# A change to a kernel

A Trainium2 kernel in raw Bass. Each change is traced through the code before it is run; then its result is given, and at the end why.

## The inputs

From the reference program:

~~~python
kernel_name = 'mk_cond_resid_d4_seqx_r2_8e56ab'
~~~

The reference program's inputs, by name, type and shape:

~~~text
x: float32 [2, 2048, 512]
cond_1024: float32 [2, 512]
L0_cond_W1: float32 [512, 512]
L0_cond_b1: float32 [512]
L0_cond_W2: float32 [512, 512]
L0_cond_b2: float32 [512]
L1_cond_Wx: float32 [512, 512]
L1_cond_Wh: float32 [512, 512]
L1_cond_b: float32 [512]
L2_cond_W_router: float32 [8, 1024]
L2_cond_router_bias: float32 [8]
L2_cond_s_w1: float32 [2, 1024, 512]
L2_cond_s_w3: float32 [2, 1024, 512]
L2_cond_s_w2: float32 [2, 512, 1024]
L2_cond_r_w1: float32 [8, 512, 512]
L2_cond_r_w2: float32 [8, 512, 512]
L3_cond_W: float32 [512, 1024]
L3_cond_b: float32 [512]
L3_cond_alpha: float32 [512]
~~~

## The kernel

This version passes the check below. Parts that the changes do not touch are left out, as marked.

~~~python
from contextlib import ExitStack
import numpy as np
import concourse.bass as bass
from concourse import mybir
ALU = mybir.AluOpType
ACT = mybir.ActivationFunctionType
AX = mybir.AxisListType
F32 = mybir.dt.float32
F32R = mybir.dt.float32r
F16 = mybir.dt.float16
I32 = mybir.dt.int32
P = 128
BATCH, TIME, D = 2, 2048, 512
KD = D // P
SEGS = 32
STEPS = TIME // SEGS
LANES = SEGS * BATCH
TOKENS = BATCH * TIME
CHUNK_STEPS = 4
CW = CHUNK_STEPS * LANES
CHUNKS = TOKENS // CW
TOL = 2.0 ** -19
EXPERTS = 8
GW = 512
def wait_alone(eng, semaphore, value, least):
    if not isinstance(value, int):
        eng.compute_val(value)
    eng.wait_ge(semaphore, least)
    eng.wait_ge(semaphore, value)
def scan_layer(nc, name, src, x_in, x_out, cond, ident, ones, warm, rough, leaky, parts, gate=None, ready=None):
# ... lines 31 to 35 left out
    CHECK_LINKS, MARKS = 4, 4
    with ExitStack() as ctx:
        sb = lambda n, s, d=F32: ctx.enter_context(nc.sbuf_tensor(f"{name}_{n}", s, d))
        sems = []
        def sem(n):
            sems.append(nc.alloc_semaphore(name=f"{name}_{n}"))
            return sems[-1]
        psum = lambda n, s: ctx.enter_context(nc.psum_tensor(f"{name}_{n}", s, F32))
        if gate:
# ... lines 45 to 48 left out
            xo = [gate["xres"][:, i] for i in range(2)]
# ... lines 50 to 54 left out
        else:
            xs, x_hi, x_lo, hist, xo = (ready[n] for n in ("xs", "x_hi", "x_lo", "hist", "xo"))
            wr_hi, wr_lo, wx_hi, wx_lo, b2, inv_scale, decay = (ready[n] for n in ("wr_hi", "wr_lo", "wx_hi", "wx_lo", "b2", "inv_scale", "decay"))
        mx = sb("mx", [P, 4])
        h_hi = sb("h_hi", [P, KD, LANES + BATCH], F16) if gate else ready["h_hi"]
        h_lo = sb("h_lo", [P, KD, LANES + BATCH], F16)
        e_prev, e_diff = sb("e_prev", [P, KD, LANES - BATCH]), sb("e_diff", [P, KD, LANES - BATCH])
        running = sb("running", [1, 1], I32)
        acc = [psum(f"acc{i}", [P, KD, CW]) for i in range(2)]
        pm = psum("pm", [P, 512]) if gate else ready["pm"]
        if leaky:
            hd, ones16, x_scale = ready["hd"], ready["ones16"], ready["x_scale"]
            gt, gz, arg = sb("gt", [P, KD, LANES]), sb("gz", [P, KD, LANES]), sb("arg", [P, KD, LANES])
        if gate:
            w1, w2 = sb("w1", [P, KD, D]), sb("w2", [P, KD, D])
            wrt, b12 = sb("wrt", [P, KD, EXPERTS]), sb("b12", [P, 2, KD])
            pre, sig, hid = (sb(n, [P, KD, BATCH]) for n in ("pre", "sig", "hid"))
            gate2 = sb("gate2", [P, KD, BATCH])
            pg = [psum(f"pg{i}", [P, 512]) for i in range(3)]
            cond_in, ident_in, w1_in, w2_in, small_in = sem("cond_in"), sem("ident_in"), sem("w1_in"), sem("w2_in"), sem("small_in")
            row_mm, row_out, g_mm, lt_mm, lt_out = (sem(n) for n in ("row_mm", "row_out", "g_mm", "lt_mm", "lt_out"))
            pre_done, sig_done, hid_done, gate_done = (sem(n) for n in ("pre_done", "sig_done", "hid_done", "gate_done"))
            grow, xmax = sb("grow", [BATCH, D]), sb("xmax", [P, CHUNKS, CHUNK_STEPS])
            mxs, top, diag = sb("mxs", [P, 4]), sb("top", [4, 1]), sb("diag", [4, 4])
            lt2, sel = sb("lt2", [BATCH, EXPERTS]), sb("sel", [BATCH, P])
            inv, scl, fac = gate["inv"], gate["scl"], gate["fac"]
            s_chain, s_hop = sem("s_chain"), sem("s_hop")
            x_scaled = sem("x_scaled")
            raw = [b[:].rearrange("p (k n) -> p k n", k=KD) for b in gate["stage"]]
            raw_in, summed_up = [sem("raw_in0"), sem("raw_in1")], sem("summed_up")
        wr_in, wx_in, b_in = sem("wr_in"), sem("wx_in"), sem("b_in")
        x_loaded = [sem(f"x_loaded{i}") for i in range(CHUNKS // 2)] if gate else ready["x_loaded"]
        zeroed, w_chain, w_mm = sem("zeroed"), sem("w_chain"), sem("w_mm")
        wr_hi_ready, wx_hi_ready, wr_ready, wx_ready = sem("wr_hi_ready"), sem("wx_hi_ready"), sem("wr_ready"), sem("wx_ready")
        b_ready, bias_set, marked, h0_ready = sem("b_ready"), sem("bias_set"), sem("marked"), sem("h0_ready")
        x_hi_ready, x_ready, bulk_done = sem("x_hi_ready"), sem("x_ready"), sem("bulk_done")
        pre_ready, g_ready, gz_ready, arg_ready = sem("pre_ready"), sem("g_ready"), sem("gz_ready"), sem("arg_ready")
        hi_ready, lo_ready, h32_ready, hd_ready = sem("hi_ready"), sem("lo_ready"), sem("h32_ready"), sem("hd_ready")
# ... lines 93 to 114 stand in the diff
                chunk(i, (i + WARM) % 2, SKIP + i, None, None, (SKIP + i + 2) % CHUNKS)
        def full_chunks(eng, r, chunk):
            o0, u0 = (r - 1) * CHUNKS, (r - 1) * (CHUNKS // 2)
            q0 = o0 + WARM
            chunk(q0, 0, 0, o0, u0, 2)
            with eng.Fori(0, 6) as i:
                chunk(q0 + i * 2 + 1, 1, i * 2 + 1, o0 + i * 2 + 1, u0 + i, i * 2 + 3)
                chunk(q0 + i * 2 + 2, 0, i * 2 + 2, o0 + i * 2 + 2, u0 + i + 1, i * 2 + 4)
            chunk(q0 + 13, 1, 13, o0 + 13, u0 + 6, 15)
            chunk(q0 + 14, 0, 14, o0 + 14, u0 + 7, None)
            chunk(q0 + 15, 1, 15, o0 + 15, u0 + 7, None)
        summing = [False]
        is_first = lambda c, j: isinstance(c, int) and c == 0 and j == 0
        rough_chunk = lambda q: isinstance(q, int) and q < ROUGH
        first_fine = lambda q: gate is not None and isinstance(q, int) and q == ROUGH
        is_end = lambda c, o: o is not None and isinstance(c, int) and c == CHUNKS - 1
        xs_chunk = lambda c: xs[:, bass.ds(c, 1)].rearrange("p o k n -> p (o k) n")
        quarter = lambda c, j: xs[:, bass.ds(c, 1), j, :].rearrange("p o n -> p (o n)")
        with nc.Block() as block:
            @block.sync
            def _(sp):
                for s in (hi_ready, lo_ready, h32_ready):
                    sp.sem_inc(s, parts)
                sp.sem_inc(hd_ready, 1)
                for s in stored:
                    sp.sem_inc(s, 16)
                sp.sem_inc(summed, 2)
                if gate:
                    sp.dma_start(cond[:], gate["cond"]).then_inc(cond_in, 16)
                    sp.dma_start(w1[:], gate["w1"]).then_inc(w1_in, 16)
                    sp.dma_start(ident[:], gate["ident"]).then_inc(ident_in, 16)
                    sp.dma_start(wraw[:, 0], src["wr"]).then_inc(wr_in, 16)
                    sp.dma_start(ones[:], gate["ones"]).then_inc(ident_in, 16)
                    sp.dma_start(b12[:, 0, :], gate["b1"]).then_inc(small_in, 16)
# ... lines 149 to 153 left out
                    sp.dma_start(bias[:], src["b"]).then_inc(b_in, 16)
                    sp.dma_start(wraw[:, 1], src["wx"]).then_inc(wx_in, 16)
                else:
                    ready["last_store"](sp)
                for i in range(CHUNKS // 2):
                    c = (SKIP - SKIP % 2 + 2 * i) % CHUNKS
                    if gate or c // 2 not in ready["loaded"]:
                        if not gate:
                            sp.wait_ge(*ready["stored"])
# ... lines 163 to 166 left out
                def store(q, p, c, o, u, ahead):
                    sp.wait_ge(summed, o + 3)
                    sp.dma_start(x_out[bass.ds(c, 1)].rearrange("o p k n -> p (o k) n"), xo[p]).then_inc(stored[p], 16)
                    if summing[0] and not isinstance(c, int):
                        wait_alone(sp, summed_up, c, 1)
                        sp.dma_start(raw[p], gate["norms"][bass.ds(c + 1, 1)].rearrange("o p r n -> p (o r) n")).then_inc(raw_in[p], 16)
                def full_round(r):
                    summing[0] = gate is not None and isinstance(r, int)
                    full_chunks(sp, r, store)
                    if summing[0]:
                        for i in range(2):
                            sp.wait_ge(raw_in[i], 16 * (1 + (CHUNKS - 4) // 2))
                    if leaky or not isinstance(r, int):
                        for p in range(2):
                            wait_alone(sp, stored[p], r * (CHUNKS // 2) * 16 + 16, 16)
                over_rounds(sp, lambda: None, full_round)
            @block.gpsimd
            def _(pool):
# ... lines 185 to 188 left out
            def _(pe):
# ... lines 190 to 193 left out
                def gate_turns():
                    for m in range(KD):
                        mm = nc.tensor.matmul(pg[1][:, BATCH * m:BATCH * m + BATCH], grow[:, m * P:(m + 1) * P], ident[0:BATCH, 0:BATCH], start=True, stop=True)
                    mm.then_inc(g_mm, 1)
                def mark():
                    zeros = h_lo[:].rearrange("p k n -> p (k n)")
                    for again in range(MARKS):
# ... lines 201 to 204 left out
                if gate:
# ... lines 206 to 209 left out
                    gate_rows(cond, w1)
# ... lines 211 to 214 left out
                    nc.tensor.matmul(pm[0:1, 0:P], mx[:, 2:3], ident[:], start=True, stop=True).then_inc(w_mm, 1)
                    pe.wait_ge(w_chain, 2)
                    nc.tensor.matmul(pm[:, P:P + 1], ones[0:1, :], mx[0:1, 3:4], start=True, stop=True).then_inc(w_mm, 1)
                    pe.wait_ge(small_in, 80)
                    for k in range(KD):
                        mm = nc.tensor.matmul(pg[2][0:BATCH, 0:EXPERTS], cond[:, k, :], wrt[:, k, :], start=(k == 0), stop=(k == KD - 1))
# ... lines 221 to 249 left out
                def chunk(q, p, c, o, u, ahead):
                    rough = rough_chunk(q)
                    for j in range(CHUNK_STEPS):
# ... lines 253 to 286 left out
                        if summing[0] and isinstance(c, int) and (c, j) == (14, 0):
                            pe.wait_ge(s_chain, 5)
                            nc.tensor.matmul(pm[0:4, P:2 * P], mxs[:, 0:4], ident[:], start=True, stop=True).then_inc(s_hop, 1)
                        if summing[0] and isinstance(c, int) and (c, j) == (14, 2):
                            pe.wait_ge(s_chain, 7)
                            nc.tensor.matmul(pm[:, 2 * P:2 * P + 4], ones[:], diag[:], start=True, stop=True).then_inc(s_hop, 1)
# ... lines 293 to 301 left out
                def full_round(r):
                    summing[0] = gate is not None and isinstance(r, int)
                    if not isinstance(r, int):
                        for m in range(KD):
                            bulk((r - 1) * CHUNKS + WARM, 0, m, False)
                    full_chunks(pe, r, chunk)
                    pe.wait_ge(check, (r - 1) * CHECK_LINKS + 2)
                    nc.tensor.matmul(pm[0:1, 0:P], mx[:, 0:1], ident[:], start=True, stop=True).then_inc(check_row, 1)
                over_rounds(pe, warm_round, full_round)
            @block.scalar
            def _(act):
# ... lines 313 to 387 left out
                def full_round(r):
                    if not isinstance(r, int):
                        q0 = (r - 1) * CHUNKS + WARM
                        wait_alone(act, bulk_done, q0, WARM)
                        for i in range(2):
                            for k in range(KD):
                                split(q0 + i, i, i, k)
                    full_chunks(act, r, chunk)
                over_rounds(act, warm_round, full_round)
            @block.vector
            def _(dve):
# ... lines 399 to 426 left out
                def shared_scales(c, j):
# ... lines 428 to 435 left out
                    elif (c, j) == (14, 1):
                        dve.wait_ge(s_hop, 1)
                        tied_s(lambda: nc.vector.tensor_reduce(top[:], pm[0:4, P:2 * P], AX.X, ALU.max),
                               lambda: nc.vector.tensor_scalar(diag[:], ident[0:4, 0:4], top[:, 0:1], None, ALU.mult))
# ... lines 440 to 451 left out
                    elif (c, j) == (15, 1):
                        nc.vector.tensor_copy(gate["ident16"][:], ident[:])
# ... lines 454 to 473 left out
                else:
                    dve.sem_inc(x_ready, KD)
                    ready["last_sum"]()
                dve.wait_ge(zeroed, 2 if gate else 1)
                if gate:
                    link(nc.vector.tensor_copy(h_hi[:, :, 0:BATCH], cond[:]))
                nc.vector.tensor_tensor(h_lo[:, :, 0:BATCH], cond[:], h_hi[:, :, 0:BATCH], ALU.subtract).then_inc(h0_ready, 1)
# ... lines 481 to 491 left out
                def chunk(q, p, c, o, u, ahead):
                    for j in range(CHUNK_STEPS):
# ... lines 494 to 521 left out
                        if o is not None:
                            if j == 0:
                                wait_alone(dve, stored[p], (u + 1) * 16, 16)
# ... lines 525 to 531 left out
                        if summing[0]:
# ... lines 533 to 539 left out
                        if summing[0] and not isinstance(c, int):
# ... lines 541 to 551 left out
                                    scale_x((SKIP + 4 + i // KD) % CHUNKS, i % KD)
                turn = [1, 0]
                def tied(ins):
                    turn[1] += 1
                    ins.then_inc(check, 1)
                    dve.wait_ge(check, (turn[0] - 1) * CHECK_LINKS + turn[1])
                def warm_round():
                    if gate:
                        for k in range(KD):
                            low(0, WARM % 2, SKIP, k)
                        assert (WARM - 1) * CHUNK_STEPS * 3 == (CHUNKS - 4) * KD
                        for i in range(1, 3):
                            for k in range(KD):
                                scale_x((SKIP + i) % CHUNKS, k)
                        dve.wait_ge(wr_hi_ready, 1)
                        dve.wait_ge(lt_mm, 2)
                        nc.vector.tensor_copy(gate["lt"][:], pg[2][:, EXPERTS:2 * EXPERTS])
                        dve.wait_ge(wx_hi_ready, 1)
                        nc.vector.scalar_tensor_tensor(wx_lo[:], wraw[:, 1], scale[:, 0:1], wx_hi[:], ALU.mult, ALU.subtract).then_inc(wx_ready, 1)
                    for k in range(KD):
                        low(1, (1 + WARM) % 2, SKIP + 1, k)
                    warm_chunks(chunk)
                    nc.vector.tensor_copy(e_prev[:], hist[1][:, :, CW - LANES:CW - BATCH])
                def full_round(r):
                    summing[0] = gate is not None and isinstance(r, int)
                    if summing[0]:
                        dve.wait_ge(x_scaled, CHUNKS * KD)
                    if not isinstance(r, int):
                        for i in range(2):
                            for k in range(KD):
                                low((r - 1) * CHUNKS + WARM + i, i, i, k)
                    turn[:] = [r, 0]
                    full_chunks(dve, r, chunk)
                    nc.vector.tensor_copy(e_prev[:], hist[1][:, :, CW - LANES:CW - BATCH])
                    dve.wait_ge(check_row, r)
# ... lines 587 to 593 stand in the diff
MATRIX = KD * D
RBASE = 2 * MATRIX
EBASE = HID * 2 * TILE
ARENA = RBASE + 2 * EXPERTS * 2 * MATRIX
SLOT_TILES = (2 * TOKENS + EXPERTS * (P - 1)) // P
SLOTS = SLOT_TILES * P
TILES = TOKENS // P
GROUP_TILES = GW // P
NORMS_S, NORMS_R = 12, 16
PART_GROUPS = 4
ORDER = ((7, 0, 1, 2), (3, 4, 5, 6))
RETURNS = (1, 2, 0, 7)
EARLY = ((4, 8), (5, 9), (0, 10), (1, 10), (2, 11), (3, 11), (7, 12))
ROUGH_CHUNK, ROUGH_STEPS, ROUGH_AT = 2, 28, 35
LISTED = 8
LISTS = 2 * TILES // LISTED
SCALED = 18
X2_STORED = 16 + 16 * (CHUNKS // 2)
Y_STORED = [16 * ((SLOT_TILES + 1 - i) // 2) for i in range(2)]
ROWS_RING = 4
LEAD = 2
def matrix_end(b):
    last = RBASE + (b + 1) * 2 * MATRIX - 1
    return last // (2 * TILE) if last < EBASE else None
def row_ring(keep, t):
    half = t % ROWS_RING
    return keep[("xh", "xl")[half // 2]][0][:, half % 2].rearrange("p k n -> p (k n)")
def next_scan(nc, keep, base):
    at = [base]
    def put(n, dims, dtype, words):
        t = nc.alloc_sbuf_tensor_at(f"leaky_{n}", dims, dtype, offset=at[0])
        at[0] += words * (2 if dtype == F16 else 4)
        return t
    lane = lambda n, dtype: [put(f"{n}{i}", [P, KD, CW], dtype, KD * CW) for i in range(2)]
    xs = put("xs", [P, CHUNKS, KD, CW], F32, CHUNKS * KD * CW)
    x_hi, x_lo, hist, xo = lane("x_hi", F16), lane("x_lo", F16), lane("hist", F32), [t[:] for t in lane("xo", F32)]
    assert at[0] <= base + 2 * EBASE
    at[0] = base + 2 * EBASE
    at[0] += 4 * (2 * KD * CW + 4 * D)
    wr_hi, wr_lo = (put(n, [P, KD, D], F16, MATRIX) for n in ("wr_hi", "wr_lo"))
    wx_hi, wx_lo = (put(n, [P, KD, D], F16, MATRIX) for n in ("wx_hi", "wx_lo"))
    assert at[0] <= base + 2 * ARENA
    return {"xs": xs, "x_hi": x_hi, "x_lo": x_lo, "hist": hist, "xo": xo, "wr_hi": wr_hi, "wr_lo": wr_lo, "wx_hi": wx_hi, "wx_lo": wx_lo,
            "b2": keep["b2"], "x_scale": keep["lk_px"], "inv_scale": keep["lk_inv"], "decay": keep["decay"], "x_loaded": keep["lk_loaded"], "loaded": [g for g, _ in EARLY],
            "pm": keep["p2"][0], "stored": (keep["stored"][(PART_GROUPS - 1 + 1) % 2], 16 * PART_GROUPS), **rough_state(keep["stage"])}
# ... lines 639 to 649 left out
def shared_part(nc, src, part, keep, x_in, x_out, dram):
    first_part = part == 0
    arena, ident = keep["arena"], keep["ident"]
# ... lines 653 to 656 left out
    ITEMS = PART_GROUPS * HID
# ... lines 658 to 660 left out
    with ExitStack() as ctx:
        sb = lambda n, s, d=F32: ctx.enter_context(nc.sbuf_tensor(f"sh{part}_{n}", s, d))
        sem = lambda n: ctx.enter_context(nc.semaphore(f"sh{part}_{n}"))
        psum = lambda n, s: ctx.enter_context(nc.psum_tensor(f"sh{part}_{n}", s, F32))
        stage, xres, xh, xl = (keep[n] for n in ("stage", "xres", "xh", "xl"))
# ... lines 666 to 688 left out
        stored, STORED = keep["stored"], 0 if first_part else 16 * (PART_GROUPS // 2)
# ... lines 690 to 692 left out
        if first_part:
            la = scratch(2 * KD * CW, "p (c k n) -> p c k n", c=2, k=KD)
            la_hi, la_lo = (scratch(KD * GW // 2, "p (k t) -> p k t", F16, k=KD) for _ in range(2))
            turned = scratch(GROUP_TILES * D, "p (j c) -> p j c", F16, j=GROUP_TILES)
            T3 = [P, TILES, EXPERTS]
            s, sel, eq, key, one1, one2, both, g = (scratch(TILES * EXPERTS, "p (t e) -> p t e", e=EXPERTS) for _ in range(8))
            top, den, ok, rec = (scratch(TILES) for _ in range(4))
# ... lines 700 to 711 left out
            room, base, ends = scratch(EXPERTS), scratch(EXPERTS), scratch(EXPERTS)
# ... lines 713 to 716 left out
            whole_i, part_i = (scratch(2 * TILES, "p (c t) -> p c t", I32, c=2) for _ in range(2))
            whole_f, part_f = (scratch(2 * TILES, "p (c t) -> p c t", c=2) for _ in range(2))
            assert at[0] <= EBASE + 4 * KD * CW + 2 * KD * GW
            at[0] = EBASE + 4 * KD * CW + 2 * KD * GW
            at_lane = [scratch(LISTED * P // 2, "p (i n) -> p i n", F16, i=LISTED) for _ in range(2)]
            in_tile = [scratch(LISTED * (SLOT_TILES + 1) // 2, "p (i n) -> p i n", F16, i=LISTED) for _ in range(2)]
# ... lines 723 to 730 left out
        else:
            xold = scratch(2 * KD * CW, "p (c k n) -> p c k n", c=2, k=KD)
            ya, yb = [scratch(D) for _ in range(2)], [scratch(D) for _ in range(2)]
# ... lines 734 to 736 left out
            scan, cond = keep["scan"], keep["cond"]
# ... lines 738 to 759 left out
        def split_at(j):
            last = matrix_end(order[j])
            return E_AT + j if last is None else (PART_GROUPS - 1) * HID + (last - 1) + 1
        def stage_load(q):
            if q < LOADED:
                return src["shared_w"][load_tile(q)], TILE
            q -= LOADED
            if not first_part:
                return src[("l3_wr", "l3_wx")[q]].rearrange("p k n -> p (k n)"), MATRIX
            if q < NORMS_R:
                return src["norms_r"][q].rearrange("p r n -> p (r n)"), MATRIX
            return src["routed_w"][order[q - NORMS_R]], MATRIX
# ... lines 772 to 775 left out
        def returned(n):
            gl, i = divmod(n, HID)
            step = 1 if gl == PART_GROUPS - 1 else 2
# ... lines 779 to 786 left out
        with nc.Block() as block:
            @block.sync
            def _(sp):
# ... lines 790 to 796 left out
                def load_x(gl):
                    if gl >= 2:
                        sp.wait_ge(stored[slot(gl)], STORED + 16 * (gl // 2))
                    c = 2 * group[gl]
                    sp.dma_start(xres[slot(gl)][:], x_in[c:c + 2].rearrange("c p k n -> p c k n")).then_inc(x_loaded[slot(gl)], 16)
# ... lines 802 to 806 left out
                def store_x(gl):
# ... lines 808 to 811 left out
                    sp.dma_start(x_out[c:c + 2].rearrange("c p k n -> p c k n"), xres[slot(gl)][:]).then_inc(stored[slot(gl)], 16)
                def load_look(a):
                    if a:
                        sp.wait_ge(la_lo_ready, KD * a)
                    if a == LOOKS - 1:
                        for s_in in keep["x2_stored"]:
                            sp.wait_ge(s_in, X2_STORED)
                    sp.dma_start(la, x_in[2 * a:2 * a + 2].rearrange("c p k n -> p c k n")).then_inc(la_in, 16)
                def turn_look(a, k):
                    if a and k == 0:
                        sp.wait_ge(xt_stored, 16 * a)
                    for half, (x, ready) in enumerate(((la_hi, la_hi_ready), (la_lo, la_lo_ready))):
                        sp.wait_ge(ready, KD * a + k + 1)
# ... lines 825 to 833 left out
                def finished(g):
                    if g in group:
                        gl = group.index(g)
                        sp.wait_ge(stored[slot(gl)], STORED + 16 * (gl // 2 + 1))
                    else:
                        sp.wait_ge(old_out, 16 * (RETURNS.index(g) + 1))
                def load_pair(v):
# ... lines 841 to 846 left out
                    sp.dma_start(scan["z"][v % 2], x_out[c][:, :, half * 2 * LANES:(half + 1) * 2 * LANES]).then_inc(z_in[v % 2], 16)
                def load_chunks(g):
                    sp.wait_ge(h_used, (PART_GROUPS - 1) * HID + (4 * (g + 1) * KD * CW - 1) // (2 * TILE) + 1)
                    finished(g)
                    sp.dma_start(scan["xs"][:, 2 * g:2 * g + 2], x_out[2 * g:2 * g + 2].rearrange("c p k n -> p c k n")).then_inc(keep["lk_loaded"][g], 16)
# ... lines 852 to 854 left out
                if not first_part:
                    load_old(0)
                    sp.dma_start(brow[:], src["l3_b"]).then_inc(b_in, 16)
                    sp.dma_start(decay[:], src["l3_alpha"]).then_inc(b_in, 16)
                if first_part:
                    load_look(0)
                    sp.dma_start(consts, src["route_const"]).then_inc(const_in, 16)
                    sp.dma_start(bias, src["router_bias"].partition_broadcast(P)).then_inc(const_in, 16)
                load_stage(LEAD)
                for n in range(ITEMS):
# ... lines 865 to 872 left out
                    if i == 1 and gl:
                        store_x(gl - 1)
                        if gl + 1 < PART_GROUPS:
                            load_x(gl + 1)
                    if first_part:
# ... lines 878 to 890 left out
                        if n == ITEMS - 6:
                            sp.wait_ge(stored[0], 16 * (PART_GROUPS // 2))
# ... lines 893 to 895 left out
                    elif i == 9:
                        store_old(gl)
                        if gl + 1 < PART_GROUPS:
                            load_old(gl + 1)
                    if not first_part:
# ... lines 901 to 908 left out
                        for g, item in EARLY:
                            if n == (PART_GROUPS - 1) * HID + item:
# ... lines 911 to 913 left out
                else:
                    sp.wait_ge(old_out, 16 * PART_GROUPS)
            @block.tensor
            def _(pe):
# ... lines 918 to 964 left out
                def spread_max(links, w, turn):
                    pe.wait_ge(chain, links + 2 * turn)
                    if turn == 0:
                        mm = nc.tensor.matmul(px[0:w, 0:P], mxs[:, 0:w], ident[:], start=True, stop=True)
# ... lines 969 to 971 left out
                def rough_step(s):
# ... lines 973 to 980 left out
                    for m in range(KD):
                        cols = slice(m * P, (m + 1) * P)
                        for k in range(KD):
                            nc.tensor.matmul(acc[:, m, :], scan["wx_hi"][:, k, cols], scan["x16"][s // 2 % 2][:, k, s % 2 * LANES:(s % 2 + 1) * LANES],
                                             start=(m == 0 and k == 0), stop=False, skip_group_check=True)
                    for m in range(KD):
                        nc.tensor.matmul(acc[:, m, :], b2[:, m * P:(m + 1) * P], scan["ones16"][:, 0:LANES], start=False, stop=False, skip_group_check=True)
                    for m in range(KD):
                        for k in range(KD):
                            mm = nc.tensor.matmul(acc[:, m, :], scan["wr_hi"][:, k, m * P:(m + 1) * P], scan["h_hi"][:, k, BATCH:], start=False,
# ... lines 991 to 994 left out
                for n in range(ITEMS):
# ... lines 996 to 1000 left out
                    if not first_part and n == MAX_AT + 3:
                        pe.wait_ge(chain, 2)
                        nc.tensor.matmul(px[0:2, 0:P], lk_mx[:, 0:2], ident[:], start=True, stop=True).then_inc(hop, 1)
                    if not first_part and n == MAX_AT + 5:
                        pe.wait_ge(chain, 4)
                        nc.tensor.matmul(px[:, P:P + 2], keep["ones"][0:2, :], lk_diag[0:2, 0:2], start=True, stop=True).then_inc(hop, 1)
# ... lines 1007 to 1029 left out
            def _(act):
# ... lines 1031 to 1037 left out
                def split_matrix(j):
# ... lines 1039 to 1044 left out
                    if last is not None:
                        act.wait_ge(h_used, (PART_GROUPS - 1) * HID + last)
# ... lines 1047 to 1051 left out
                def split_x(gl, k):
                    if k == 0 and gl:
                        act.wait_ge(x_loaded[slot(gl)], 16 * ((gl + 1) // 2))
                    nc.scalar.activation(xh[slot(gl)][:, :, k, :], xres[slot(gl)][:, :, k, :], ACT.Copy, scale=scl[:, 0:1]).then_inc(xh_ready, 1)
# ... lines 1056 to 1081 left out
                for n in range(ITEMS):
# ... lines 1083 to 1085 left out
                    if 4 <= i < 4 + KD and gl + 1 < PART_GROUPS:
# ... lines 1087 to 1103 left out
                    elif n == MAX_AT + 6:
                        act.wait_ge(stage_in[LOADED % 2], in_stage(LOADED))
                        act.wait_ge(chain, SCALED)
                        nc.scalar.activation(scan["wr_hi"][:], wr_raw, ACT.Copy, scale=lk_scale[:, 0:1]).then_inc(wr_hi_ready, 1)
                    elif n == MAX_AT + 7:
                        act.wait_ge(stage_in[(LOADED + 1) % 2], in_stage(LOADED + 1))
                        nc.scalar.activation(scan["wx_hi"][:], wx_raw, ACT.Copy, scale=lk_wx[:, 0:1]).then_inc(wx_hi_ready, 1)
# ... lines 1111 to 1116 left out
                    if not first_part and 0 <= n - ROUGH_AT < ROUGH_STEPS:
                        step = n - ROUGH_AT
                        act.wait_ge(pre_ready, step + 1)
                        nc.scalar.activation(scan["gt"], acc[:], ACT.Sigmoid, scale=keep["lk_inv"][:, 0:1]).then_inc(g_ready, 1)
                        act.wait_ge(arg_ready, step + 1)
                        nc.scalar.activation(scan["h_hi"][:, :, BATCH:], scan["gz"], ACT.Tanh).then_inc(hi_ready, 1)
# ... lines 1123 to 1127 left out
                    if not first_part and n >= ITEMS - 2:
# ... lines 1129 to 1131 left out
                        for k in range(KD):
                            nc.scalar.activation(scan["x_hi"][c % 2][:, k, :], scan["xs"][:, c, k, :], ACT.Copy, scale=lk_px[:, 0:1]).then_inc(split_done, 1)
# ... lines 1134 to 1140 left out
            def _(dve):
# ... lines 1142 to 1170 left out
                def split_x(gl, k):
                    dve.wait_ge(xh_ready, KD * (gl - part) + k + 1)
                    nc.vector.scalar_tensor_tensor(xl[slot(gl)][:, :, k, :], xres[slot(gl)][:, :, k, :], scl[:, 0:1], xh[slot(gl)][:, :, k, :],
# ... lines 1174 to 1180 left out
                def routed_scales(turn):
# ... lines 1182 to 1186 left out
                    elif turn == 1:
                        dve.wait_ge(hop, 3)
                        link(nc.vector.tensor_reduce(row[0:2, :], px[0:2, 0:P], AX.X, ALU.max))
                        link(nc.vector.tensor_scalar(diag[0:2, 0:2], ident[0:2, 0:2], row[0:2, 0:1], None, ALU.mult))
# ... lines 1191 to 1223 left out
                def rooms():
# ... lines 1225 to 1229 left out
                    link(nc.vector.tensor_reduce(base, grid, AX.X, ALU.add))
                    link(nc.vector.tensor_tensor(ends, base, room, ALU.add))
# ... lines 1232 to 1236 left out
                def spots_of():
                    link(nc.vector.tensor_tensor(sel, place[:, 0:256].rearrange("p (t e) -> p t e", e=EXPERTS), every(base), ALU.add))
# ... lines 1239 to 1254 left out
                def add_rows(number, a, kind, j):
                    dst = xres[slot(a)] if kind == "own" else xold
# ... lines 1257 to 1287 left out
                def leave(gl):
                    dve.wait_ge(h_used, HID * (gl + 1))
                    if first_part and gl == 0:
                        for s_in in keep["x2_stored"]:
# ... lines 1292 to 1294 left out
                    add_shared(nc, keep, part, slot(gl))
# ... lines 1296 to 1338 left out
                def scan_scale(step):
# ... lines 1340 to 1345 left out
                    elif step == 2:
                        dve.wait_ge(hop, 1)
                        link(nc.vector.tensor_reduce(lk_diag[0:2, 2:3], px[0:2, 0:P], AX.X, ALU.max))
                        link(nc.vector.tensor_scalar(lk_diag[0:2, 0:2], ident[0:2, 0:2], lk_diag[0:2, 2:3], None, ALU.mult))
# ... lines 1350 to 1373 left out
                    elif step == 4:
                        dve.wait_ge(wr_hi_ready, 1)
                        nc.vector.scalar_tensor_tensor(scan["wr_lo"][:], wr_raw, lk_scale[:, 0:1], scan["wr_hi"][:], ALU.mult, ALU.subtract)
                    elif step == 5:
                        dve.wait_ge(wx_hi_ready, 1)
                        nc.vector.scalar_tensor_tensor(scan["wx_lo"][:], wx_raw, lk_wx[:, 0:1], scan["wx_hi"][:], ALU.mult, ALU.subtract)
                    elif step == 6:
                        dve.wait_ge(wr_hi_ready, 1)
                        link(nc.vector.memset(scan["h_hi"], 0.0))
                        link(nc.vector.memset(scan["hd"], 0.0))
                        link(nc.vector.memset(scan["ones16"], 2.0 ** 10))
                        nc.vector.tensor_copy(scan["h_hi"][:, :, 0:BATCH], cond[:]).then_inc(rough_room, 1)
                    elif step == 7:
                        nc.vector.tensor_tensor(scan["hd"][:, :, 0:BATCH], cond[:], decay[:].unsqueeze(2).broadcast_to([P, KD, BATCH]), ALU.mult).then_inc(hd_ready, 1)
                def rough_input(v):
                    dve.wait_ge(z_in[v % 2], 16 * (v // 2 + 1))
                    nc.vector.tensor_scalar(scan["x16"][v % 2], scan["z"][v % 2], lk_px[:, 0:1], None, ALU.mult).then_inc(x16_ready, 1)
                def rough_sum(s):
                    z = scan["z"][s // 2 % 2][:, :, s % 2 * LANES:(s % 2 + 1) * LANES]
                    dve.wait_ge(g_ready, s + 1)
                    nc.vector.tensor_tensor(scan["gz"], scan["gt"], z, ALU.mult).then_inc(gz_ready, 1)
                    dve.wait_ge(gz_ready, s + 1)
                    dve.wait_ge(hd_ready, s + 1)
                    nc.vector.tensor_tensor(scan["gz"], scan["gz"], scan["hd"][:, :, BATCH:], ALU.add).then_inc(arg_ready, 1)
                def rough_left(s):
                    dve.wait_ge(hi_ready, s + 1)
                    nc.vector.tensor_tensor(scan["hd"][:, :, BATCH:], scan["h_hi"][:, :, BATCH:], decay[:].unsqueeze(2).broadcast_to([P, KD, LANES]),
# ... lines 1401 to 1413 left out
                for n in range(ITEMS):
# ... lines 1415 to 1421 left out
                    if 4 <= i < 4 + KD and gl + 1 < PART_GROUPS:
# ... lines 1423 to 1464 left out
                if not first_part:
# ... lines 1466 to 1468 left out
                    for k in range(KD):
                        nc.vector.scalar_tensor_tensor(scan["x_lo"][c % 2][:, k, :], scan["xs"][:, c, k, :], lk_px[:, 0:1], scan["x_hi"][c % 2][:, k, :],
# ... lines 1471 to 1476 left out
            def _(pool):
                if first_part:
                    token_of = keep["token_of"]
                    nc.clear_and_free_semaphores(keep["spent"])
# ... lines 1481 to 1483 left out
                    pool.wait_ge(p1_filled, 2 * (PART_GROUPS - 1) * HID)
# ... lines 1485 to 1487 left out
                else:
# ... lines 1489 to 1491 left out
                    for number in range(8 * PART_GROUPS):
# ... lines 1493 to 1499 left out
def add_shared(nc, keep, part, slot):
    for m in range(KD):
        x = keep["xres"][slot][:, :, m, :]
        nc.vector.scalar_tensor_tensor(x, keep["p2"][m][:].rearrange("p (c n) -> p c n", c=2), keep["fac"][:, 1:2], x, ALU.mult, ALU.add
                                       ).then_inc(keep["p2_free"][part], 1)
def store_last(sp, keep, part, x_out):
    slot, c = (PART_GROUPS - 1 + part) % 2, 2 * ORDER[part][-1]
    sp.wait_ge(keep["p2_free"][part], KD * PART_GROUPS)
    sp.dma_start(x_out[c:c + 2].rearrange("c p k n -> p c k n"), keep["xres"][slot][:]).then_inc(keep["stored"][slot], 16)
def turned_x(keep):
    both = keep["xres"][0][:, 0].rearrange("p k n -> p (k n)").bitcast(F16)
    return [both[:, i * 2 * D:(i + 1) * 2 * D] for i in range(2)]
def routed_part(nc, src, keep, x_in, x_out, dram):
# ... lines 1513 to 1516 left out
    y = [keep["xres"][0][:, 1, 2 * j:2 * j + 2, :].rearrange("p k n -> p (k n)") for j in range(2)]
    scl, xres, xh, xl = keep["scl"], keep["xres"][1], keep["xh"][1], keep["xl"][1]
    with ExitStack() as ctx:
        sb = lambda n, s, d=F32: ctx.enter_context(nc.sbuf_tensor(f"ro_{n}", s, d))
# ... lines 1521 to 1527 left out
        pf, py = [psum(f"pf{i}", [P, D]) for i in range(2)], [psum(f"py{i}", [P, D]) for i in range(2)]
# ... lines 1529 to 1532 left out
        stored = keep["y_stored"]
        with nc.Block() as block:
            @block.gpsimd
            def _(pool):
# ... lines 1537 to 1541 left out
            def _(sp):
# ... lines 1543 to 1552 left out
                def store(t):
                    sp.wait_ge(y_ready, t + 1)
                    sp.dma_start(dram["y"][t * P:(t + 1) * P, :], y[t % 2]).then_inc(stored[t % 2], 16)
                for q in range(LEAD):
                    sp.dma_start(keep["stage"][q][:, 0:TILE], src["shared_w"][q + 1]).then_inc(stage_in, 16)
                for t in range(SLOT_TILES):
# ... lines 1559 to 1565 left out
                    if t == 2:
                        for b in range(2):
                            sp.wait_ge(keep["stored"][b], 16 * (PART_GROUPS // 2))
                        c = 2 * ORDER[1][0]
                        sp.dma_start(xres[:], x_in[c:c + 2].rearrange("c p k n -> p c k n")).then_inc(x_loaded, 16)
# ... lines 1571 to 1574 left out
            def _(pe):
# ... lines 1576 to 1603 left out
            def _(act):
                def leave(t):
                    act.wait_ge(s_done, t + 1)
                    if t >= 2:
                        act.wait_ge(stored[t % 2], 16 * (t // 2))
                    nc.scalar.activation(y[t % 2], py[t % 2][:], ACT.Copy, scale=2.0 ** -12).then_inc(y_ready, 1)
                for t in range(SLOT_TILES):
                    act.wait_ge(f_done, t + 1)
                    if t >= 2:
                        act.wait_ge(hs_ready, t - 1)
                    nc.scalar.activation(h[t % 2], pf[t % 2][:], ACT.Gelu, scale=fac[:, 2:3]).then_inc(g_done, 1)
                    act.wait_ge(g_done, t + 1)
                    if t >= 2:
                        act.wait_ge(ht_in[t % 2], 16 * (t // 2))
                    nc.scalar.activation(hs[t % 2][:, 0:D], h[t % 2], ACT.Copy, scale=fac[:, 3:4]).then_inc(hh_ready, 1)
                    if t >= LAG:
                        leave(t - LAG)
                    if SPLIT_AT <= t < SPLIT_AT + KD:
                        act.wait_ge(x_loaded, 16)
                        nc.scalar.activation(xh[:, :, t - SPLIT_AT, :], xres[:, :, t - SPLIT_AT, :], ACT.Copy, scale=scl[:, 0:1]).then_inc(xh_ready, 1)
                for t in range(SLOT_TILES - LAG, SLOT_TILES):
                    leave(t)
            @block.vector
            def _(dve):
                add_shared(nc, keep, 0, (PART_GROUPS - 1) % 2)
                for t in range(SLOT_TILES):
                    dve.wait_ge(hh_ready, t + 1)
                    nc.vector.scalar_tensor_tensor(hs[t % 2][:, D:2 * D], h[t % 2], fac[:, 3:4], hs[t % 2][:, 0:D], ALU.mult, ALU.subtract).then_inc(hs_ready, 1)
                    if SPLIT_AT <= t < SPLIT_AT + KD:
                        k = t - SPLIT_AT
                        dve.wait_ge(xh_ready, k + 1)
                        nc.vector.scalar_tensor_tensor(xl[:, :, k, :], xres[:, :, k, :], scl[:, 0:1], xh[:, :, k, :], ALU.mult, ALU.subtract).then_inc(xl_ready, 1)
                dve.wait_ge(xl_ready, KD)
def build(nc, src, out, x2, x3, dram):
    with ExitStack() as ctx:
        sb = lambda n, s, d=F32: ctx.enter_context(nc.sbuf_tensor(n, s, d))
        ident, ones, ident16 = sb("ident", [P, P]), sb("ones", [4, P]), sb("ident16", [P, P], F16)
        cond, lt, wrx = sb("cond", [P, KD, BATCH]), sb("lt", [P, EXPERTS]), sb("wrx", [P, KD, EXPERTS])
        sums = sb("sums", [P, NORMS_S + NORMS_R, KD])
        inv, scl, fac = sb("inv", [P, 6]), sb("scl", [P, 6]), sb("fac", [P, 6])
        stage, xres0 = [sb(f"stage{i}", [P, MATRIX]) for i in range(2)], sb("xres0", [P, 2, KD, CW])
# ... lines 1645 to 1651 stand in the diff
        base = nc.sbuf_base
        keep = {**kept, "spent": spent, "x2_stored": x2_stored, "cond": cond, "ident": ident, "ones": ones, "arena": sm("arena", [P, ARENA], F16),
                "xres": [xres0, sm("xres1", [P, 2, KD, CW])], "xh": pair("xh", F16), "xl": pair("xl", F16),
                "wr_both": sm("router_both", [P, KD, 2 * EXPERTS], F16), "gsel": sm("gsel", [P, 2, TILES]), "slots": sm("slots", [P, 2, TILES], I32),
                "token_of": sm("token_of", [P, SLOT_TILES], I32), "owner": sm("owner", [1, SLOT_TILES], I32),
                "brow": sm("brow", [1, D]), "b_lo": sm("b_lo", [1, D], F16), "b2": sm("b2", [P, D], F16), "decay": sm("decay", [P, KD]),
                "lk_scale": sm("lk_scale", [P, 1]), "lk_inv": sm("lk_inv", [P, 1]), "lk_mx": sm("lk_mx", [P, 6]),
                "lk_px": sm("lk_px", [P, 1]), "lk_wx": sm("lk_wx", [P, 1]), "lk_diag": sm("lk_diag", [2, 3]),
                "p2": [ctx.enter_context(nc.psum_tensor(f"p2_{i}", [P, GW], F32)) for i in range(KD)], "p2_free": [sem(f"p2_free{i}") for i in range(2)],
# ... lines 1661 to 1667 stand in the diff
        shared_part(nc, src, 1, keep, x2, x3, dram)
        scan_layer(nc, "leaky", {}, x3, out, cond, ident, ones, 28, 0, True, 2, None, keep["scan"])
def layout(inputs):
    a = {k: np.asarray(v) for k, v in inputs.items()}
    def rows(w):
        return np.ascontiguousarray(w.reshape(-1, P, w.shape[-1]).transpose(1, 0, 2))
    def column(v):
        return np.ascontiguousarray(v.reshape(KD, P).T)
    x = a["x"].reshape(BATCH, SEGS, CHUNKS, CHUNK_STEPS, KD, P).transpose(2, 5, 4, 3, 1, 0).reshape(CHUNKS, P, KD, CW)
    w3 = a["L3_cond_W"]
    wr = a["L2_cond_W_router"]
    hid = lambda w: w.reshape(HID, P, KD, P).transpose(0, 3, 2, 1).reshape(HID, P, PIECE)
    s1, s3 = (hid(a[f"L2_cond_s_{n}"].reshape(HID * P, D)) for n in ("w1", "w3"))
    s2 = a["L2_cond_s_w2"].transpose(0, 2, 1).reshape(HID, P, D)
    back = lambda w: w.transpose(0, 2, 1).reshape(EXPERTS, KD, P, D).transpose(0, 2, 1, 3).reshape(EXPERTS, 1, P, MATRIX)
    routed = np.concatenate([back(a["L2_cond_r_w1"]), back(a["L2_cond_r_w2"])], axis=1).reshape(2 * EXPERTS, P, MATRIX)
    blocks = lambda *names: np.concatenate([a[f"L2_cond_{n}"].reshape(-1, P, KD, D) for n in names])
    shared = np.concatenate([s1, s3, s2], axis=2)
    leads = np.stack([np.pad(shared[i], ((0, 0), (0, MATRIX - TILE))).reshape(P, KD, D) for i in (2, 1)])
    norms = np.concatenate([blocks("s_w1", "s_w3", "s_w2"), leads])
    t, e = np.arange(TILES), np.arange(EXPERTS)
    same, earlier = np.equal.outer(e, e), np.less.outer(t, t)
    moved = (earlier[:, None, :, None] & same[None, :, None, :]).reshape(TILES * EXPERTS, TILES * EXPERTS)
    total = np.tile(same, (TILES, 1))
    offset = np.concatenate([moved, total], axis=1).reshape(2, P, -1).transpose(1, 0, 2).reshape(P, -1)
    upper = np.triu(np.ones((P, P)), 1)
    each = lambda v: np.tile(np.ravel(v), (P, 1))
    before = each(np.less.outer(e, e).T)
    route_const = np.concatenate([each(np.arange(P)), np.arange(TOKENS).reshape(TILES, P).T - 2048, upper, offset, before, each(np.arange(EXPERTS, 0, -1)), each(np.arange(SLOT_TILES + 1) * P)],
                                 axis=1).astype(np.float32)
    return {
        "x": np.ascontiguousarray(x),
        "cond": np.ascontiguousarray(a["cond_1024"].T.reshape(KD, P, BATCH).transpose(1, 0, 2)),
        "w1": rows(a["L0_cond_W1"].T), "b1": column(a["L0_cond_b1"]),
        "w2": rows(a["L0_cond_W2"].T), "b2": column(a["L0_cond_b2"]),
# ... lines 1703 to 1708 left out
        "ident": np.eye(P, dtype=np.float32), "ones": np.ones((4, P), np.float32), "sel": np.equal.outer(np.arange(BATCH), np.arange(P) % BATCH).astype(np.float32),
    }
def restore(y):
    return np.ascontiguousarray(
        y.reshape(CHUNKS, P, KD, CHUNK_STEPS, SEGS, BATCH).transpose(5, 4, 0, 3, 2, 1).reshape(BATCH, TIME, D))
def declare(nc, arrays):
    from concourse import mybir as _mybir
    src = {n: nc.dram_tensor(f"in_{n}", a.shape, _mybir.dt.from_np(a.dtype), kind="ExternalInput").ap() for n, a in arrays.items()}
    shape = (CHUNKS, P, KD, CW)
    out = nc.dram_tensor("out_0", shape, F32, kind="ExternalOutput").ap()
    x2 = nc.dram_tensor("x2", shape, F32, kind="Internal").ap()
    x3 = nc.dram_tensor("x3", shape, F32, kind="Internal").ap()
    dram = {"xt": nc.dram_tensor("x2_rows", (TOKENS, 2 * D), F16, kind="Internal").ap(),
            "y": nc.dram_tensor("routed_rows", (SLOTS, D), F32, kind="Internal").ap()}
    return src, out, x2, x3, dram
# ... lines 1724 to 1731 left out
~~~

## The check

Each version is built for the chip and then run in the instruction-level simulator with its race detector on. The run must end, and the outputs must be finite and agree with the reference within bounds. A version can fail by a data race, a semaphore race, a deadlock, NaN or inf, wrong values, a read of memory that it has not written, or a refusal by the build. The simulator fills memory that was never written with NaN and refuses most reads of bytes that still belong to an earlier tile.

## Change 1, to the kernel above

~~~diff
--- before.py
+++ after.py
@@ -93,22 +93,34 @@
         summed = sem("summed")
         stored = [sem("stored0"), sem("stored1")]
         check, check_row = sem("check"), sem("check_row")
+        further = {}
         def over_rounds(eng, warm_round, full_round):
             with eng.register(f"{name}_{eng.engine.name}_running") as go:
+                summing[0] = False
                 warm_round()
                 full_round(1)
                 settled = eng.mark_branch_hint_location()
                 again, over = f"{name}_{eng.engine.name}_again", f"{name}_{eng.engine.name}_over"
                 eng.wait_ge(check, CHECK_LINKS)
                 eng.reg_load(go, running[0:1, 0:1])
-                eng.br_eq(go, 0, on_true=over, on_false=again).branch_hint(settled)
-                with nc.body(again, valid_engines=[eng.engine]):
-                    with eng.Fori(2, SEGS + 2) as r:
-                        with eng.If_ne(go, 0):
-                            full_round(r)
-                            wait_alone(eng, check, r * CHECK_LINKS, CHECK_LINKS)
-                            eng.reg_load(go, running[0:1, 0:1])
-                    eng.br(over)
+                checked = nc.cur_bb
+                def further_rounds():
+                    with nc.body(again, parent=checked, valid_engines=[eng.engine]):
+                        with eng.register(f"{name}_{eng.engine.name}_further") as more:
+                            eng.reg_load(more, running[0:1, 0:1])
+                            with eng.Fori(2, SEGS + 2) as r:
+                                with eng.If_ne(more, 0):
+                                    full_round(r)
+                                    wait_alone(eng, check, r * CHECK_LINKS, CHECK_LINKS)
+                                    eng.reg_load(more, running[0:1, 0:1])
+                        eng.br(over)
+                if gate:
+                    eng.br_ne(go, 0, on_true=again, on_false=over)
+                    further[eng.engine] = further_rounds
+                else:
+                    eng.br_eq(go, 0, on_true=over, on_false=again).branch_hint(settled)
+                    further_rounds()
+                    ready["further"][eng.engine]()
                 nc.switch_bb(over)
         def warm_chunks(chunk):
             for i in range(WARM):
@@ -587,7 +599,7 @@
                     tied(nc.vector.tensor_reduce(mx[0:1, 3:4], pm[0:1, 0:P], AX.X, ALU.max))
                     tied(nc.vector.tensor_scalar(running[:], mx[0:1, 3:4], TOL, None, ALU.is_gt))
                 over_rounds(dve, warm_round, full_round)
-        return [s for s in sems if s not in stored], stored
+        return [s for s in sems if s not in stored], stored, further
 HID = 16
 PIECE = KD * P
 TILE = 3 * PIECE
@@ -1645,7 +1657,7 @@
         l1 = {"wx": src["l1_wx"], "wr": src["l1_wr"], "b": src["l1_b"]}
         gate = {n: src[n] for n in ("ident", "ones", "cond", "w1", "w2", "b1", "b2", "router_t", "router_x", "sel", "norms")}
         kept = {"lt": lt, "wrx": wrx, "sums": sums, "inv": inv, "scl": scl, "fac": fac, "ident16": ident16, "stage": stage}
-        spent, x2_stored = scan_layer(nc, "rnn", l1, src["x"], x2, cond, ident, ones, 20, 8, False, 1, {**gate, **kept, "xres": xres0})
+        spent, x2_stored, further = scan_layer(nc, "rnn", l1, src["x"], x2, cond, ident, ones, 20, 8, False, 1, {**gate, **kept, "xres": xres0})
         sm = lambda n, s, d=F32: ctx.enter_context(nc.sbuf_tensor(n, s, d))
         sem = lambda n: ctx.enter_context(nc.semaphore(n))
         pair = lambda n, d: [sm(f"{n}{i}", [P, 2, KD, CW], d) for i in range(2)]
@@ -1661,7 +1673,7 @@
                 "xt_in": [sem(f"xt_in{i}") for i in range(2)], "y_stored": [sem(f"y_stored{i}") for i in range(2)],
                 "stored": [sem(f"stored{i}") for i in range(2)], "rows_in": [sem(f"rows_in{i}") for i in range(ROWS_RING)],
                 "lk_loaded": [sem(f"lk_loaded{i}") for i in range(CHUNKS // 2)]}
-        keep["scan"] = {**next_scan(nc, keep, base), "last_sum": lambda: add_shared(nc, keep, 1, PART_GROUPS % 2),
+        keep["scan"] = {**next_scan(nc, keep, base), "further": further, "last_sum": lambda: add_shared(nc, keep, 1, PART_GROUPS % 2),
                         "last_store": lambda sp: store_last(sp, keep, 1, x3)}
         shared_part(nc, src, 0, keep, x2, x3, dram)
         routed_part(nc, src, keep, x2, x3, dram)
~~~

### Trace

1. The diff by hunk.
   - `over_rounds`: adds a dict `further` and `summing[0] = False` before `warm_round()`. The bb after the `reg_load` is kept as `checked`. The repeat loop moves into `further_rounds()`, which has its own register `more` and `parent=checked`.
   - For the gated scan ("rnn"), the branch becomes `br_ne(go, 0, on_true=again, on_false=over)` and the loop body is stored unbuilt. For "leaky", the old `br_eq` with its hint stays, its own body is emitted, then the stored rnn body.
   - The return of `scan_layer` gains `further`; `build` unpacks three values and `keep["scan"]` carries `further`.
   - No tensor, bank or semaphore is added. There is one extra register per engine during the repeat loop.

2. Branch sense. Before, `go == 0` went to `over` and anything else to `again`. Now `br_ne(go, 0, on_true=again, on_false=over)` sends nonzero to `again` and zero to `over`. The meaning is the same. `running` comes from `tensor_scalar(..., TOL, None, ALU.is_gt)` into I32, so it is 0 or 1.

3. Does each stored body exist when the leaky scan asks for it? `ready["further"][eng.engine]()` is called from leaky's `over_rounds`. The printed calls are `over_rounds(sp, ...)`, `(pe, ...)`, `(act, ...)` and `(dve, ...)`, none under `if gate`, so rnn fills the four keys first. The gpsimd block's lines are left out; no pool `over_rounds` is printed. `keep["scan"]` is built after rnn's call returns and before leaky's, so the dict is full.

4. Late binding. `further_rounds` closes over `eng`, `full_round`, `again`, `over`, `checked`, which are locals of one `over_rounds` call. Each engine therefore keeps its own set. `go` is not used inside the body; its register scope has closed by the time rnn's body is emitted, and a body still reading `go` could meet a reassigned register. `more` is acquired and loaded inside the body instead, which closes that.

5. The `summing` flag. Formerly the order per engine was: warm, `full_round(1)` sets True, `full_round(r)` with a register value sets False. The next engine's warm round saw False. With the rnn body deferred, the flag stays True after sync's `full_round(1)`. Would tensor's warm chunks then take `if summing[0] and isinstance(c, int)` branches, or vector's warm chunks take `if summing[0]:`? The added `summing[0] = False` before `warm_round()` closes it. When the deferred body is built, `full_round(r)` assigns `isinstance(r, int)`, False, before `full_chunks`. On act, the printed `full_round` does not set the flag: formerly it inherited pe's final False. Now act gets False from the reset and keeps it through `full_round(1)`, as before. On deferred emission, act's body would inherit whatever the last engine left.

6. That last point needs following. Leaky emission order is sync, tensor, scalar, vector. The sync and tensor rnn bodies each set rnn's list to False through their own `full_round(r)`, so scalar's body is built with False, and vector's sets False itself. Leaky's own `summing` is a separate list.

7. Other Python state: `turn[:] = [r, 0]` is set in vector's `full_round` before `full_chunks`, and the `tied` calls start from it. For r=2 the first tied wait is (2-1)*4+1 = 5 and the fourth is 8, matching `wait_alone(eng, check, r * CHECK_LINKS, ...)` = 8. `turn` is local to rnn's vector function, so leaky's warm and full rounds do not disturb it.

8. Semaphores at run time. `nc.clear_and_free_semaphores(keep["spent"])` runs in `shared_part` 0, built before the deferred body. Does the body wait on numbers that now belong to others? In machine order the body is reached only from rnn's `checked` bb and ends in `eng.br(over)`, rnn's over, ahead of that part. The numbers in its instructions are the rnn ones and are untouched at that moment. Whether the builder objects to a freed handle being named is not shown; the handles are plain objects from `alloc_semaphore`.

9. Memory. rnn's tensors left their ExitStack, and their bytes may be handed on to later tensors. The body's instructions carry fixed addresses and execute while those bytes are still rnn's. When rnn converges after round 1, the body never executes and adds no access.

10. Re-read of `running`. `go` is loaded after `wait_ge(check, CHECK_LINKS)`, then `more` from the same word. Could vector overwrite it between an engine's two loads? The next write is the fourth tied op of round 2, behind `check_row` from pe and behind products of act. Sync's stores gate vector through `wait_alone(dve, stored[p], (u + 1) * 16, 16)`: at r=2, u0=8 needs 144, and only sync's round-2 stores, issued after its `more` load, supply the later ones. No engine can lag past its load, and all of them read the same value as `go`.

11. Cached engine values. A value built in an earlier bb may be reused by a child. With the default parent, the deferred body would inherit leaky's values, which have not been computed when rnn runs. `parent=checked` restricts inheritance to bbs that precede the branch. Could a register the body takes hold something live across rnn's `over`? The printed later parts mostly use Python `range` loops with integer indices; no such live value is printed.

12. Block placement. rnn's `again` is emitted after leaky's, whose body ends in `eng.br(over)`, so nothing falls through into it. Afterwards `nc.switch_bb(over)` selects leaky's own `over`, a local of its frame. Names carry the "rnn" or "leaky" prefix, so labels do not collide. In rnn the hint location `settled` is marked and not used; the Trainium skill does not say that a mark needs a branch.

13. Return values. rnn's call unpacks three, and leaky's result is discarded. `further` is created inside `scan_layer` before the return, so the name is bound.

14. Weighing. The executed path for a converged round is the old one with an inverted branch. The riskiest new thing is building rnn's loop after its semaphores and tensors have been released. `parent=checked`, `more` and the fixed run-time position before `over` answer it. What remains is a builder refusal over freed handles, the unused hint mark or register liveness, none of which the printed lines show. The forecast is a pass.

Verdict before the run: it passes the check (chance of passing: 80 in 100).

### Result

The version passed the check. It also gave the right result on a Trainium2 chip.

## Why change 1 passed

A near version read memory that it had not written, or went out of bounds:

~~~text
RuntimeError: Attempt to read data for sbuf tensor rnn_xmax (id: 49) accessed memory that's uninitialized
~~~

From that version to this one:

~~~diff
--- before.py
+++ after.py
@@ -97,4 +97,5 @@
         def over_rounds(eng, warm_round, full_round):
             with eng.register(f"{name}_{eng.engine.name}_running") as go:
+                summing[0] = False
                 warm_round()
                 full_round(1)
~~~

The repeat loop of the gated scan is now traced late. The easiest break is Python state: `summing` is one list shared by all engines of a scan. Previously the register-valued `full_round(r)` ran straight after `full_round(1)` on each engine, and on sync, tensor and vector it set the flag back to False. With the rnn body stored in `further`, sync's `full_round(1)` leaves True behind. The added `summing[0] = False` before `warm_round()` restores False for each engine's warm pass. This rule comes from the code.

The near version differs only by that line. Its flag stays True into the tensor, scalar and vector warm rounds. Vector's `chunk` has `if summing[0]:`, so the warm pass emits summing work meant for round 1. The message names `rnn_xmax`, uninitialized. Likely a `shared_scales` step in the warm pass reads `xmax` before all `CHUNKS` columns are filled; the reading line is left out.

The late body itself is held by its closures, its own `more` loaded from `running`, `parent=checked`, and `eng.br(over)` to rnn's own label. Sync and tensor bodies set the flag False before scalar's is traced.

The trace in hindsight. The forecast was right. Step 5 decided it: it followed the flag from sync's `full_round(1)` into the next warm rounds and closed it with the reset; step 6 covered the deferred bodies. The result settles the doubts of steps 8, 11 and 12 as far as the build goes: freed handles, late registers and the unused `settled` mark are accepted. Step 11's account of inherited values was a guess about the builder, and step 10 leaned on left-out vector and scalar lines. Whether any tested run enters the rnn repeat body is not shown, so its execution counts as not run.

To carry over. When a traced block is moved to a later point of the build, list each Python flag it used to leave changed, and check that every later reader still finds the value it needs.
